# A change to a kernel

A Trainium2 kernel in raw Bass. Each change is traced through the code before it is run; then its result is given, and at the end why.

## The inputs

From the reference program:

~~~python
kernel_name = 'mk_adj_preln_d4_adj_r2_3ebd68'
~~~

The reference program's inputs, by name, type and shape:

~~~text
x: float32 [128, 64, 256]
adj: float32 [64, 64]
L0_gnn_Wq: float32 [256, 256]
L0_gnn_bq: float32 [256]
L0_gnn_Wk: float32 [256, 256]
L0_gnn_bk: float32 [256]
L0_gnn_Wv: float32 [256, 256]
L0_gnn_bv: float32 [256]
L0_gnn_Wo: float32 [256, 256]
L0_gnn_bo: float32 [256]
L1_gnn_w_qkv: float32 [256, 768]
L1_gnn_w_proj: float32 [256, 256]
L1_gnn_b_proj: float32 [256]
L1_gnn_ln_gamma: float32 [256]
L1_gnn_ln_beta: float32 [256]
L2_gnn_W: float32 [256, 256]
L2_gnn_a: float32 [512, 1]
L2_gnn_beta: float32 [1]
L3_gnn_w3_w: float32 [256, 512]
L3_gnn_w3_b: float32 [256]
L3_gnn_u3_w: float32 [256, 256]
L3_gnn_u3_b: float32 [256]
L3_gnn_w4_w: float32 [256, 512]
L3_gnn_w4_b: float32 [256]
L3_gnn_w5_w: float32 [256, 512]
L3_gnn_w5_b: float32 [256]
L3_gnn_u5_w: float32 [256, 256]
L3_gnn_u5_b: float32 [256]
~~~

## The kernel

This version passes the check below. Parts that the changes do not touch are left out, as marked.

~~~python
import concourse.bass as bass
from concourse import mybir
from contextlib import ExitStack
import numpy as np
F32 = mybir.dt.float32
F32R = mybir.dt.float32r
ALU = mybir.AluOpType
ACT = mybir.ActivationFunctionType
AX = mybir.AxisListType
B, N, D = 128, 64, 256
HEADS = 8
HD = D // HEADS
P = 128
# ... lines 14 to 16 left out
CT = 4
CW = CT * P
CHUNKS = TILES // CT
FT = D // P
BANK = 512
STEPS = 3
MASKED = -3e38
def wait(eng, sem, count):
    if not isinstance(count, int) or count > 0:
        eng.wait_ge(sem, count)
# ... lines 27 to 41 left out
def f32(ap):
    return ap.bitcast(F32)
# ... lines 44 to 55 left out
class Parts:
    def __init__(self, plan, name, shape, at=None):
        size = -(-4 * int(np.prod(shape[1:])) // 32) * 32
        self.hi = plan.put(name + "_hi", shape, F32R, at)
        self.lo = plan.put(name + "_lo", shape, F32R, None if at is None else at + size)
def product(pe, out, stationary, moving, begins=True, ends=True):
    terms = []
    for s, m in zip(stationary, moving):
        terms += [(s[0], m[0]), (s[0], m[1]), (s[1], m[0])]
    for n, (s, m) in enumerate(terms):
        last = pe.matmul(out, s, m, start=(begins and n == 0),
                         stop=(ends and n == len(terms) - 1))
    return last
def pair(parts, *index):
    return parts.hi[index], parts.lo[index]
# ... lines 71 to 74 left out
def network(nc, x, ident, psum, layers, a, out):
    scores, ring = psum
    high = scores
    R = P // HD
    T = 2 * CHUNKS
    SCALE = float(np.float32(1.0) / np.sqrt(np.float32(HD)))
    GROUPS = CHUNKS // 2
    HALVES = 2 * STEPS
    WX = D + 2
    with Phase(nc) as ctx:
        plan = Plan(nc)
        def sb(name, shape, dt=F32, at=None):
            return plan.put(name, shape, dt, at)
        def sem(name):
            return ctx.semaphore(nc, name)
# ... lines 90 to 126 left out
        o_n = sb("o_n", [P, 2, CT, D])
        w_stage = sb("later_w", [P, 3, FT, 2 * D])
        b_stage = sb("later_b", [P, 5, FT])
        w_ext = sb("w_ext", [P, FT, D + 2])
        a_rows = sb("a_rows", [P, 2, D])
        g_beta = sb("g_beta", [P, 1])
# ... lines 133 to 138 left out
        wa2 = Parts(plan, "wa2", [P, FT, P], start["stage"] + 8256)
# ... lines 140 to 147 left out
        att = sb("att", [P, CT, 2, N], F32, at_w1 + 6176)
        attT = sb("attT", [P, CT, P], F32, at_w1 + 8224)
        beta_ident = sb("beta_ident", [P, P], F32, at_w1 + 10272)
        adjT = sb("adjT", [P, P], F32, at_w1 + 10784)
        g_hn = sb("g_hn", [P, CT, D], F32, start["hn"])
        g_hT = Parts(plan, "g_hT", [P, FT, CW], start["hT_hi"])
        h0 = [sb("h0_a", [P, FT, CW], F32, start["qT"]), sb("h0_b", [P, FT, CW], F32, start["kT"])]
        r_hn = [sb(f"r_hn_{q}", [P, CT, D], F32, start["s"] + 4096 * n) for n, q in enumerate("ab")]
        hw_next = sb("hw_next", [P, CT, WX], F32, start["s"] + 8192)
        hu = sb("hu", [P, FT, CW], F32, start["s"] + 8192)
        r = sb("r", [P, FT, CW], F32, start["s"] + 12288)
# ... lines 159 to 165 stand in the diff
                self.stats = sb(f"{tag}_stats", [P, CT, 6], F32, at)
                self.mean_var = sb(f"{tag}_mean_var", [P, CT, 2], F32, at + 96)
# ... lines 168 to 176 left out
        gn, rn = Norm("g", start["beta"]), Norm("r", start["beta"] + 256)
# ... lines 178 to 198 left out
        xT_ready = sem("xT_ready")
# ... lines 200 to 206 left out
        s_masked = sem("s_masked")
# ... lines 208 to 227 left out
        x_final = sem("x_final")
# ... lines 229 to 237 left out
        att_cleared = sem("att_cleared")
        wa_steps = sem("wa_steps")
        gw_hi_ready = sem("gw_hi_ready")
        gw_lo_ready = sem("gw_lo_ready")
        beta_ident_ready = sem("beta_ident_ready")
# ... lines 243 to 250 left out
        g_xT_ready = sem("g_xT_ready")
        g_hT_hi_ready = sem("g_hT_hi_ready")
        g_hT_lo_ready = sem("g_hT_lo_ready")
        hw_ready = sem("hw_ready")
        hw_copied = sem("hw_copied")
        s2_ready = sem("s2_ready")
# ... lines 257 to 270 left out
        x_plus_pos = sem("x_plus_pos")
        g_x_done = sem("g_x_done")
        r_xT_ready = sem("r_xT_ready")
# ... lines 274 to 276 left out
        hu_copied = sem("hu_copied")
# ... lines 278 to 296 left out
        h0_hi_ready = sem("h0_hi_ready")
# ... lines 298 to 374 left out
        with nc.Block() as block:
# ... lines 376 to 415 left out
            def _(pool):
# ... lines 417 to 441 left out
                def shift(i, par, r):
                    pool.wait_ge(s_max, i * R + r + 1)
                    sr = s[:, par, r, :, :, :].rearrange("p t m k -> p (t m) k")
                    pool.tensor_tensor(sr, sr, mx[:, r, :].unsqueeze(2).to_broadcast([P, CT * 2, N]),
                                       ALU.subtract).then_inc(s_shifted, 1)
                def normalise(i, par, r):
                    pool.wait_ge(p_rtotal, i * R + r + 1)
                    sr = s[:, par, r, :, :, :].rearrange("p t m k -> p (t m) k")
                    pool.tensor_tensor(sr, sr, rtotal[:, r, :].unsqueeze(2).to_broadcast([P, CT * 2, N]),
                                       ALU.mult).then_inc(p_ready, 1)
                def beta_to_x(i, lay):
                    if in_second(i - 1, lay):
                        pool.wait_ge(hn_ready, i)
                        if in_second(i - 2, lay):
                            pool.wait_ge(x_plus_beta, 16 * (i - 1 - CHUNKS))
                        pool.dma_start(x_of(i - 1, lay, 0, CT), beta_less_one[:], accum_op=ALU.add)\
                            .then_inc(x_plus_beta, 16)
                def o_to_x(i, par, lay):
# ... lines 460 to 467 left out
                def scale(i, par, lay):
                    if in_second(i - 3, lay):
                        pool.wait_ge(o_n_ready, i - 3 - CHUNKS + 1)
                        pool.tensor_tensor(o_n[:, 1 - par, :, :], o_n[:, 1 - par, :, :],
                                           gamma[:].unsqueeze(1).to_broadcast([P, CT, D]),
                                           ALU.mult).then_inc(o_scaled, 1)
                def body(i, par, lay):
# ... lines 475 to 482 stand in the diff
                    if in_first(i - 1, lay):
                        if isinstance(i, int) and i == 1:
# ... lines 485 to 498 left out
                def norm(ln, c, q):
# ... lines 500 to 509 left out
                def g_shift(c):
                    pool.wait_ge(e_max, c + 1)
                    pool.tensor_tensor(e[:], e[:], g_mx[:].unsqueeze(2).to_broadcast([P, CT, N]),
                                       ALU.subtract).then_inc(e_shifted, 1)
                def group(g):
                    norm(gn, g * 2 + 2, 0)
                    norm(gn, g * 2 + 3, 1)
                    g_shift(g * 2 + 2)
                    norm(rn, g * 2 + 2, 0)
                    g_shift(g * 2 + 3)
# ... lines 520 to 544 stand in the diff
            def _(act):
                def normalise(i, par, lay):
                    act.wait_ge(rstd_ready, i + 3)
                    if exists(i + 1):
                        wait(act, xT_ready, (i + 2) * FT)
                    for t in range(CT):
                        last = act.activation(hn[:, t:t + 1, :], x_of(i + 2, lay, t, 1), ACT.Relu,
                                              bias=shift_by[:, par, t:t + 1], scale=rstd[:, par, t:t + 1])
                    last.then_inc(hn_ready, 1)
# ... lines 554 to 557 left out
                def copy_projection(c, n, dst, lay):
                    for m in range(FT):
                        act.wait_ge(qk_ready, c * 2 * FT + n * FT + m + 1)
                        bank = ring[:, (2 + m) if n == 0 else m, :]
# ... lines 562 to 566 left out
                def exponential(i, par, r):
                    act.wait_ge(s_shifted, i * R + r + 1)
                    act.activation(s[:, par, r, :, :, :], s[:, par, r, :, :, :], ACT.Exp).then_inc(p_exp, 1)
# ... lines 570 to 575 left out
                def copy_pT(i):
                    for r in range(R):
                        act.wait_ge(pT_ready, (i - 1) * R + r + 1)
                        act.activation(pT[:, r, :, :].rearrange("p t q -> p (t q)"), ring[:, r, :],
                                       ACT.Copy).then_inc(pT_copied, 1)
# ... lines 581 to 592 left out
                def o_high(c):
                    for g in range(2):
                        act.wait_ge(oT_ready, c * 2 + g + 1)
                        act.activation(
                            oT.hi[:].rearrange("p m (t g q) -> p g t m q", t=CT, g=2)[:, g],
                            ring[:, g, :].rearrange("p (t m q) -> p t m q", t=CT, m=FT),
                            ACT.Copy).then_inc(oT_hi_ready, 1)
                def weight_high(n):
# ... lines 601 to 603 left out
                    act.activation(wT[mats[n]].hi[:], prep_bank(n).rearrange("p (k o) -> p k o", k=FT), ACT.Copy,
                                   scale=0.5 if mats[n] == "u5" else 1.0).then_inc(wT_hi_ready, 1)
                def body(i, par, lay):
                    if exists(i - 1):
# ... lines 608 to 613 stand in the diff
                            exponential(i, par, r)
                    if exists(i - 1):
                        o_high(i - 1)
# ... lines 617 to 622 stand in the diff
                            act.wait_ge(wa_steps, 2)
                            act.activation(g_w.hi[:], w_ext[:], ACT.Copy).then_inc(gw_hi_ready, 1)
# ... lines 625 to 637 left out
                    if exists(i + 2):
# ... lines 639 to 644 stand in the diff
                        act.activation(parts[0]["o"].hi[:], stage[:, 3, :, :], ACT.Copy).then_inc(w_hi_ready, 1)
                        act.activation(bv_rows[:], col_bias[:, 2, :].unsqueeze(2).to_broadcast([P, FT, P]), ACT.Copy)\
# ... lines 647 to 652 left out
                def norm_rows(ln, dst, c, q, read=None):
# ... lines 654 to 656 left out
                    if read is not None:
                        wait(act, *read)
                    for t in range(CT):
                        last = act.activation(dst[:, t:t + 1, :], rows_of(c, t, 1), ACT.Relu,
                                              bias=ln.shift_by[:, q, t:t + 1], scale=ln.rstd[:, q, t:t + 1])
# ... lines 662 to 671 stand in the diff
                def g_exponential(c):
                    act.wait_ge(e_shifted, c + 1)
                    act.activation(e[:], e[:], ACT.Exp).then_inc(e_exp, 1)
                def graph_out(c, psum=ring, bank=2):
                    wait(act, g_x_done, c)
                    for g in range(2):
                        act.wait_ge(y_ready, c * 2 + g + 1)
                        act.activation(y_neg[:, 2 * g:2 * g + 2, :], psum[:, bank + g, :].rearrange("p (t c) -> p t c", t=2),
# ... lines 680 to 690 stand in the diff
                        for q in range(2):
# ... lines 692 to 716 left out
                    if not s.last:
                        for m in range(FT):
                            act.wait_ge(agg_ready, n * FT + m + 1)
                            act.activation(agg.hi[:, m, :], high[:, m, :], ACT.Copy).then_inc(agg_hi_ready, 1)
                    if not s.first:
                        for m in range(FT):
                            act.wait_ge(hv_ready, (n - 1) * FT + m + 1)
                            act.activation(hv[:, m, :], high[:, 2 + m, :], ACT.Tanh, bias=bias[:, 2, m:m + 1])\
                                .then_inc(hv_done, 1)
# ... lines 726 to 733 stand in the diff
                        if not s.first:
# ... lines 735 to 743 left out
                    if s.graph_a is not None:
                        copy_hw(s.graph_a, 2)
                        copy_hw(s.graph_a, 3)
                    if s.graph_b is not None:
# ... lines 748 to 789 stand in the diff
                def carry(sm, count):
# ... lines 791 to 821 left out
                def mask_and_max(i, par, r, lay):
                    dve.wait_ge(s_ready, i + 1)
                    dve.scalar_tensor_tensor(
                        sr(par, r), scores[:, r, :].rearrange("p (a k) -> p a k", k=N), SCALE,
                        masks[layer_of(i, lay)][:].unsqueeze(1).to_broadcast([P, CT * 2, N]),
                        ALU.mult, ALU.add).then_inc(s_masked, 1)
                    dve.wait_ge(s_masked, i * R + r + 1)
                    dve.reduce_max(mx[:, r, :], sr(par, r), AX.X).then_inc(s_max, 1)
                def sums(i, par, r):
                    dve.wait_ge(p_exp, i * R + r + 1)
                    dve.reduce_sum(total[:, r, :], sr(par, r), AX.X).then_inc(p_total, 1)
                    dve.wait_ge(p_total, i * R + r + 1)
                    dve.reciprocal(rtotal[:, r, :], total[:, r, :]).then_inc(p_rtotal, 1)
# ... lines 835 to 860 left out
                def o_stats(i, par, lay):
                    if in_second(i - 2, lay):
                        c = i - 2
                        dve.wait_ge(x_done, c * 2 + 2)
                        o_norm_stats(c, c - CHUNKS, par)
                def final_sum(i, par, lay):
                    if in_second(i - 4, lay):
                        c = i - 4
                        dve.wait_ge(o_scaled, c - CHUNKS + 1)
                        dve.wait_ge(x_plus_o, 16 * (c - CHUNKS + 1))
                        xc = x_of(c, lay, 0, CT)
                        dve.tensor_tensor(xc, xc, o_n[:, par, :, :], ALU.add).then_inc(x_final, 1)
# ... lines 873 to 912 left out
                def body(i, par, lay):
# ... lines 914 to 935 left out
                    if exists(i):
                        for r in range(R):
# ... lines 938 to 945 stand in the diff
                            .then_inc(bias_ready, 1)
                    if isinstance(i, int) and i == CHUNKS - 3:
                        split_low(1, range(len(names)))
                    if isinstance(i, int) and i == -1:
                        dve.wait_ge(small_loaded, 16 * len(small))
                        dve.tensor_scalar(mask_step[:], adj2[:], -1.0, 1.0, ALU.mult, ALU.add).then_inc(mask_steps, 1)
# ... lines 952 to 959 left out
                def rows_stats(ln, c, written=None):
                    if not isinstance(c, int):
                        dve.wait_ge(ln.ready, 1)
                    wait(dve, ln.ready, c)
# ... lines 964 to 971 left out
                        last = dve.bn_aggr(ln.mean_var[:, t, :], ln.stats[:, t, :])
# ... lines 973 to 982 stand in the diff
                    dve.wait_ge(hw_copied, (c + 1) * CT)
                    for g in range(2):
                        rows = slice(g * N, (g + 1) * N)
# ... lines 986 to 990 left out
                    dve.scalar_tensor_tensor(e_lrelu[:], e[:], ALPHA, e[:], ALU.mult, ALU.max).then_inc(e_leaky, 1)
# ... lines 992 to 996 left out
                def graph_attention(c):
# ... lines 998 to 1008 left out
                def copy_attT(c, psum=ring, bank=2):
                    wait(dve, y_ready, c * 2)
                    dve.wait_ge(attT_ready, c + 1)
                    dve.tensor_tensor(attT[:], psum[:, bank, :].rearrange("p (t q) -> p t q", q=P),
                                      beta_ident[:].unsqueeze(1).to_broadcast([P, CT, P]), ALU.add)\
                        .then_inc(attT_copied, 1)
                def graph_out(c, psum=ring, bank=2):
                    for g in range(2):
                        dve.wait_ge(y_read, c * 2 + g + 1)
                        xc = rows_of(c, 2 * g, 2)
                        dve.scalar_tensor_tensor(xc, psum[:, bank + g, :].rearrange("p (t c) -> p t c", t=2), 0.0, xc,
                                                 ALU.max, ALU.add).then_inc(x_plus_pos, 1)
                    dve.wait_ge(x_plus_pos, c * 2 + 2)
# ... lines 1022 to 1031 stand in the diff
                        dve.wait_ge(final_ready, c * 2 + q + 1)
                        xc = rows_of(c, 2 * q, 2)
# ... lines 1034 to 1046 left out
                def half(s):
                    n = s.n
                    if not s.first:
                        dve.wait_ge(r_done, n * FT)
                        dve.scalar_tensor_tensor(r[:], r[:], 1.0, s.h_before()[:], ALU.add, ALU.mult).then_inc(rh_done, 1)
                        dve.wait_ge(rh_hi_ready, n)
                        dve.tensor_tensor(rhp.lo[:], r[:], f32(rhp.hi[:]), ALU.subtract).then_inc(rh_lo_ready, 1)
# ... lines 1054 to 1057 left out
                    if not s.last:
                        for m in range(FT):
# ... lines 1060 to 1065 stand in the diff
                        rows_stats(gn, s.graph_stats)
                    if not s.first:
# ... lines 1068 to 1073 left out
                    if not s.last:
                        dve.wait_ge(hu_copied, (n + 1) * FT)
# ... lines 1076 to 1083 stand in the diff
                            dve.tensor_tensor(hp[s.other].lo[:, m, :], h[s.other][:, m, :],
                                              f32(hp[s.other].hi[:, m, :]), ALU.subtract).then_inc(h_lo_ready, 1)
                    if not s.last:
# ... lines 1087 to 1147 stand in the diff
                    return [pair(parts_, slice(None), k, slice(m * P, (m + 1) * P)) for k in range(FT)]
                hT_moving = [pair(hT, slice(None), k, slice(None)) for k in range(FT)]
                def scores_of(i):
                    for t in range(CT):
                        for g in range(2):
                            tok = slice(t * P + g * N, t * P + (g + 1) * N)
                            for m in range(2):
                                for r in range(R):
                                    rows = slice(r * HD, (r + 1) * HD)
# ... lines 1157 to 1160 left out
                def rows_product(stationary, weight, bank, g, signal, hT_split=None):
                    for t in (2 * g, 2 * g + 1):
                        if hT_split is not None and t % 2 == 1:
                            pe.wait_ge(hT_lo_ready, hT_split)
                        stat = [pair(stationary, slice(None), k, slice(t * P, (t + 1) * P)) for k in range(FT)]
# ... lines 1166 to 1168 left out
                def scores_piece(i):
                    pe.wait_ge(qk_copied, (i + 1) * 2 * FT)
                    wait(pe, s_masked, i * R)
                    if isinstance(i, int) and i == 1:
# ... lines 1173 to 1178 stand in the diff
                    for r in range(R):
                        if exists(i):
# ... lines 1181 to 1186 left out
                        pe.wait_ge(p_ready, c * R + r + 1)
# ... lines 1188 to 1235 left out
                def later_weights(i):
                    if i == CHUNKS - 1:
                        pe.wait_ge(halves_added, 1)
                        pe.wait_ge(s_masked, (i + 1) * R)
                        weight_transposes(0)
                        weight_transposes(1)
# ... lines 1242 to 1247 stand in the diff
                        weight_transposes(3)
                        weight_transposes(4)
                def body(i, par, lay):
# ... lines 1251 to 1262 left out
                    if exists(i + 1):
                        c = i + 1
                        own = parts[layer_of(c, lay)]
                        for n, name in enumerate(("q", "k")):
# ... lines 1267 to 1272 left out
                            for m in range(FT):
# ... lines 1274 to 1278 left out
                                    pe.wait_ge(oT_lo_ready, (i - 1) * 2 + m + 1)
                                product(pe, ring[:, (2 + m) if n == 0 else m, :], columns(own[name], m), hT_moving)\
# ... lines 1281 to 1286 stand in the diff
                    if isinstance(i, int) and i == 0:
                        pe.wait_ge(w_loaded[3], 16)
                        pe.wait_ge(bv_spread, 1)
                        wait(pe, s_masked, R)
# ... lines 1291 to 1294 left out
                def moving(parts_):
                    return [pair(parts_, slice(None), k, slice(None)) for k in range(FT)]
                def transposes(rows, psum, bank, signal):
                    for f in range(FT):
                        for t in range(CT):
# ... lines 1300 to 1308 stand in the diff
                def graph_s2(c, psum=ring, bank=2):
                    pe.wait_ge(hw_copied, c * CT + 3)
                    product(pe, psum[:, bank, :], moving(wa2), moving(g_hT)).then_inc(s2_ready, 1)
                def graph_attT(c, psum=ring, bank=2):
                    pe.wait_ge(att_ready, c + 1)
                    for t in range(CT):
                        last = pe.transpose(psum[:, bank, t * P:(t + 1) * P],
                                            att[:, t, :, :].rearrange("p g j -> p (g j)"), ident[:])
                    last.then_inc(attT_ready, 1)
                def graph_aggregate(c, psum=ring, bank=2, src=hw):
                    pe.wait_ge(attT_copied, c + 1)
                    for g in range(2):
                        for t in (2 * g, 2 * g + 1):
# ... lines 1322 to 1330 stand in the diff
                        if s.step > 0:
                            pe.wait_ge(h_done, (n - 1) * FT)
# ... lines 1333 to 1354 left out
                        if s.after_b is not None:
                            pe.wait_ge(x_plus_pos, (s.after_b + 1) * 2)
                        for m in range(FT):
                            product(pe, ring[:, 2 + m, :], columns(wT["u3"], m), moving(hp[s.me])).then_inc(hu_ready, 1)
                        if s.step > 0:
                            pe.wait_ge(tok_copied, (s.later - 1) * 2)
                        if s.graph_a is not None:
                            if s.step == 0:
                                pe.wait_ge(r_added, n * FT)
                            graph_rows(s.graph_a)
# ... lines 1365 to 1371 stand in the diff
                            for t in range(CT):
                                last = pe.matmul(high[:, m, t * P:(t + 1) * P], rows[:, t, m * P:(m + 1) * P],
                                                 adjT[:], start=True, stop=True)
                            last.then_inc(agg_ready, 1)
                    if not s.first:
                        pe.wait_ge(rh_lo_ready, n)
                        for m in range(FT):
                            product(pe, high[:, 2 + m, :], columns(wT["u5"], m), moving(rhp), begins=False)\
# ... lines 1380 to 1387 stand in the diff
                        graph_product(s.graph_a, 1)
                    if s.graph_b is not None:
                        graph_attT(s.graph_b)
                    if not s.last:
# ... lines 1392 to 1394 left out
                        for m in range(FT):
                            product(pe, ring[:, m, :], columns(wT["w4"], m), moving(agg)).then_inc(r_ready, 1)
                    if s.graph_a is not None:
                        for t in (2, 3):
                            pe.wait_ge(hw_copied, s.graph_a * CT + t - 1)
# ... lines 1400 to 1405 stand in the diff
                    if s.graph_a is not None:
                        graph_s2(s.graph_a)
                    if s.leaves is not None:
                        pe.wait_ge(h_done, n * FT)
                        if s.enters is not None:
                            pe.wait_ge(h0_lo_ready, (s.enters + 1) * FT)
                        elif not s.last:
                            pe.wait_ge(hu_copied, (n + 1) * FT)
# ... lines 1414 to 1421 left out
                            last.then_inc(final_ready, 1)
# ... lines 1423 to 1461 stand in the diff
        x = ctx.enter_context(nc.sbuf_tensor("x", [P, TILES, D], F32))
        ident = ctx.enter_context(nc.sbuf_tensor("ident", [P, P], F32))
        scores = ctx.enter_context(nc.psum_tensor("scores", [P, 4, BANK], F32))
        ring = ctx.enter_context(nc.psum_tensor("ring", [P, 4, BANK], F32))
        ident_steps = ctx.enter_context(nc.semaphore("ident_steps"))
        ctx.enter_context(nc.allow_non_contiguous_dma(reason="small transposed and replicated loads"))
        with nc.Block() as block:
            @block.gpsimd
            def _(pool):
                pool.memset(ident[:], 0.0).then_inc(ident_steps, 1)
# ... lines 1472 to 1475 left out
        def rows(ap):
# ... lines 1477 to 1479 left out
        first = dict(adj=adj, wq=rows(a["L0_gnn_Wq"]), wk=rows(a["L0_gnn_Wk"]), wv=rows(a["L0_gnn_Wv"]),
                     wo=rows(a["L0_gnn_Wo"]), bq=a["L0_gnn_bq"], bk=a["L0_gnn_bk"], bv=a["L0_gnn_bv"],
                     bo=a["L0_gnn_bo"])
# ... lines 1483 to 1506 left out
~~~

## The check

Each version is built for the chip and then run in the instruction-level simulator with its race detector on. The run must end, and the outputs must be finite and agree with the reference within bounds. A version can fail by a data race, a semaphore race, a deadlock, NaN or inf, wrong values, a read of memory that it has not written, or a refusal by the build. The simulator fills memory that was never written with NaN and refuses most reads of bytes that still belong to an earlier tile.

## Change 1, to the kernel above

~~~diff
--- before.py
+++ after.py
@@ -159,7 +159,7 @@
         hp = [Parts(plan, "hp_a", [P, FT, CW], start["v"]), Parts(plan, "hp_b", [P, FT, CW], start["oT_hi"])]
         agg = Parts(plan, "agg", [P, FT, CW], start["pT"])
         rhp = Parts(plan, "rhp", [P, FT, CW], start["o"])
-        h = [sb(f"h_{q}", [P, FT, CW], F32, start["o_n"] + 4096 * n) for n, q in enumerate("ab")]
+        h = [sb("h_a", [P, FT, CW], F32, start["w1o_hi"]), sb("h_b", [P, FT, CW], F32, start["o_n"])]
         hv = sb("hv", [P, FT, CW], F32, start["beta_less_one"])
         class Norm:
             def __init__(self, tag, at):
@@ -475,8 +475,6 @@
                     norms(i, par, lay)
                     if isinstance(i, int) and i == T - 2:
                         norm(gn, 0, 0)
-                    if isinstance(i, int) and i == T - 1:
-                        norm(gn, 1, 1)
                     if exists(i):
                         shift(i, par, 0)
                         shift(i, par, 1)
@@ -520,25 +518,40 @@
                     norm(rn, g * 2 + 3, 1)
                 norms(-2, 0, 0)
                 iterations(pool, body)
-                body(T - 1, 1, 1)
+                norms(T - 1, 1, 1)
+                norm(gn, 1, 1)
                 pool.wait_ge(v_ready, T * 2)
+                pool.memset(att[:], 0.0).then_inc(att_cleared, 1)
                 pool.memset(adjT[:], 0.0).then_inc(adj_cleared, 1)
-                pool.memset(att[:], 0.0).then_inc(att_cleared, 1)
+                shift(T - 1, 1, 0)
+                shift(T - 1, 1, 1)
+                g_shift(0)
+                beta_to_x(T - 1, 1)
+                o_to_x(T - 1, 1, 1)
+                shift(T - 1, 1, 2)
+                shift(T - 1, 1, 3)
+                scale(T - 1, 1, 1)
+                for q in range(R):
+                    normalise(T - 1, 1, q)
+                norm(rn, 0, 0)
                 norms(T, 0, 1)
                 beta_to_x(T, 1)
                 o_to_x(T, 0, 1)
-                g_shift(0)
-                scale(T, 0, 1)
                 g_shift(1)
-                norm(rn, 0, 0)
                 norms(T + 1, 1, 1)
                 o_to_x(T + 1, 1, 1)
-                scale(T + 1, 1, 1)
-                norm(rn, 1, 1)
+                scale(T, 0, 1)
                 norms(T + 2, 0, 1)
                 o_to_x(T + 2, 0, 1)
+                norm(rn, 1, 1)
+                norm(gn, 2, 0)
+                scale(T + 1, 1, 1)
                 scale(T + 2, 0, 1)
-                group(0)
+                norm(gn, 3, 1)
+                g_shift(2)
+                norm(rn, 2, 0)
+                g_shift(3)
+                norm(rn, 3, 1)
                 with pool.Fori(1, GROUPS - 1) as g:
                     group(g)
             @block.scalar
@@ -608,6 +621,8 @@
                         copy_pT(i)
                     if exists(i + 1):
                         split_high(i + 1)
+                    if isinstance(i, int) and i == T - 2:
+                        graph_normalise(0, 0)
                     o_normalise(i, par, lay)
                     if exists(i):
                         for r in range(R - 1):
@@ -617,6 +632,8 @@
                     if exists(i):
                         exponential(i, par, R - 1)
                     if isinstance(i, int):
+                        if i == T - 2:
+                            graph_high(0, high)
                         if i == CHUNKS - 1:
                             weight_high(0)
                             weight_high(1)
@@ -639,6 +656,9 @@
                         normalise(i, par, lay)
                     if exists(i + 1):
                         copy_projection(i + 1, 1, kT, lay)
+                        if isinstance(i, int) and i == T - 2:
+                            for t in range(CT):
+                                copy_hw(0, t, high, 2)
                         copy_v(i + 1, 1 - par)
                     if isinstance(i, int) and i == -1:
                         act.wait_ge(w_loaded[3], 16)
@@ -662,10 +682,10 @@
                     last.then_inc(ln.hn_ready, 1)
                 def graph_normalise(c, q):
                     norm_rows(gn, g_hn, c, q, (g_xT_ready, c * FT))
-                def graph_high(c, psum=ring):
+                def graph_high(c, psum=ring, bank=0):
                     for f in range(FT):
                         act.wait_ge(g_xT_ready, c * FT + f + 1)
-                        act.activation(g_hT.hi[:, f, :], psum[:, f, :], ACT.Copy).then_inc(g_hT_hi_ready, 1)
+                        act.activation(g_hT.hi[:, f, :], psum[:, bank + f, :], ACT.Copy).then_inc(g_hT_hi_ready, 1)
                 def copy_hw(c, t, psum=ring, bank=2, dst=hw):
                     act.wait_ge(hw_ready, c * CT + t + 1)
                     act.activation(dst[:, t, :], psum[:, bank + t % 2, 0:WX], ACT.Copy).then_inc(hw_copied, 1)
@@ -680,11 +700,11 @@
                                        ACT.Relu, scale=-1.0).then_inc(y_read, 1)
                     act.wait_ge(y_read, c * 2 + 2)
                     act.activation(y_neg[:], y_neg[:], ACT.Exp, scale=-1.0).then_inc(y_exp_ready, 1)
-                def enter(c, me, psum=ring):
+                def enter(c, me, psum=ring, bank=2):
                     for f in range(FT):
                         act.wait_ge(r_xT_ready, c * FT + f + 1)
-                        act.activation(hp[me].hi[:, f, :], psum[:, 2 + f, :], ACT.Copy)
-                        act.activation(h0[me][:, f, :], psum[:, 2 + f, :], ACT.Copy).then_inc(h0_hi_ready, 1)
+                        act.activation(hp[me].hi[:, f, :], psum[:, bank + f, :], ACT.Copy)
+                        act.activation(h0[me][:, f, :], psum[:, bank + f, :], ACT.Copy).then_inc(h0_hi_ready, 1)
                 def half(s):
                     n = s.n
                     if s.step > 0:
@@ -726,8 +746,10 @@
                     if s.graph_a is not None:
                         copy_hw(s.graph_a, 0)
                         copy_hw(s.graph_a, 1)
-                    if s.enters is not None:
+                    if s.enters is not None and not s.first:
                         enter(s.enters, s.other)
+                    if s.first:
+                        o_normalise(T + 1, 1, 1)
                     if s.norm is not None and s.k == 4:
                         norm_rows(rn, r_hn[0], s.norm, 0, (agg_ready, (n - 3) * FT))
                     for m in range(FT):
@@ -748,42 +770,40 @@
                         graph_out(s.graph_b)
                     if s.norm is not None and s.k == 5:
                         norm_rows(rn, r_hn[1], s.norm, 1, (agg_ready, (n - 3) * FT))
+                    if s.first:
+                        graph_out(1, high, 2)
+                        norm_rows(rn, r_hn[1], 1, 1)
+                        enter(1, 1)
                     if s.graph_norm is not None:
                         graph_normalise(s.graph_norm, 0 if s.k == 0 else 1)
+                    if s.first:
+                        o_normalise(T + 2, 0, 1)
                 for n in range(3):
                     if n == 1:
                         normalise(-2, 0, 0)
                     act.wait_ge(w_loaded[n], 16)
                     act.activation(parts[0][names[n]].hi[:], stage[:, n, :, :], ACT.Copy).then_inc(w_hi_ready, 1)
                 iterations(act, body)
-                act.wait_ge(xT_ready, T * FT)
-                graph_normalise(0, 0)
                 copy_pT(T - 1)
                 o_normalise(T - 1, 1, 1)
-                for q in range(R - 1):
-                    exponential(T - 1, 1, q)
-                graph_high(0, high)
+                exponential(T - 1, 1, 0)
+                exponential(T - 1, 1, 1)
+                g_exponential(0)
+                graph_normalise(1, 1)
                 o_high(T - 2)
-                exponential(T - 1, 1, R - 1)
-                graph_normalise(1, 1)
+                exponential(T - 1, 1, 2)
+                exponential(T - 1, 1, 3)
+                graph_high(1, high, 2)
+                graph_out(0, high, 0)
+                copy_pT(T)
                 for t in range(CT):
-                    copy_hw(0, t, high, 2)
-                copy_pT(T)
-                graph_high(1, high)
+                    copy_hw(1, t, high, 2, hw_next)
+                norm_rows(rn, r_hn[0], 0, 0)
+                o_high(T - 1)
+                g_exponential(1)
+                enter(0, 0, high, 0)
                 o_normalise(T, 0, 1)
-                g_exponential(0)
-                o_high(T - 1)
-                for t in range(CT):
-                    copy_hw(1, t, high, 0, hw_next)
-                graph_out(0, high, 2)
-                g_exponential(1)
-                norm_rows(rn, r_hn[0], 0, 0)
-                graph_out(1, high, 0)
-                enter(0, 0, high)
-                o_normalise(T + 1, 1, 1)
                 act.wait_ge(b_ready, 5)
-                norm_rows(rn, r_hn[1], 1, 1)
-                o_normalise(T + 2, 0, 1)
                 halves(act, half)
             @block.vector
             def _(dve):
@@ -938,8 +958,12 @@
                             sums(i, par, r)
                     if isinstance(i, int):
                         later_weights(i)
+                    if isinstance(i, int) and i == T - 2:
+                        graph_low(0, high)
                     o_stats(i, par, lay)
                     final_sum(i, par, lay)
+                    if isinstance(i, int) and i == T - 2:
+                        rows_stats(gn, 1, x_final)
                     if isinstance(i, int) and i == 0:
                         dve.wait_ge(bias_product, 1)
                         dve.tensor_tensor(out_bias[0][:], out_bias[0][:], scores[:, 0, 0:D], ALU.add)\
@@ -973,10 +997,10 @@
                     last.then_inc(ln.stats_ready, 1)
                 def recurrence_stats(c):
                     rows_stats(rn, c, g_x_done)
-                def graph_low(c, psum=ring):
+                def graph_low(c, psum=ring, bank=0):
                     for f in range(FT):
                         dve.wait_ge(g_hT_hi_ready, c * FT + f + 1)
-                        dve.tensor_tensor(g_hT.lo[:, f, :], psum[:, f, :], f32(g_hT.hi[:, f, :]),
+                        dve.tensor_tensor(g_hT.lo[:, f, :], psum[:, bank + f, :], f32(g_hT.hi[:, f, :]),
                                           ALU.subtract).then_inc(g_hT_lo_ready, 1)
                 def graph_scores(c, psum=ring, bank=2, src=hw):
                     dve.wait_ge(s2_ready, c + 1)
@@ -1022,10 +1046,10 @@
                     dve.wait_ge(y_exp_ready, c + 1)
                     xc = rows_of(c, 0, CT)
                     dve.tensor_tensor(xc, xc, y_neg[:], ALU.add).then_inc(g_x_done, 1)
-                def enter(c, me, psum=ring):
+                def enter(c, me, psum=ring, bank=2):
                     for f in range(FT):
                         dve.wait_ge(h0_hi_ready, c * FT + f + 1)
-                        dve.tensor_tensor(hp[me].lo[:, f, :], psum[:, 2 + f, :], f32(hp[me].hi[:, f, :]),
+                        dve.tensor_tensor(hp[me].lo[:, f, :], psum[:, bank + f, :], f32(hp[me].hi[:, f, :]),
                                           ALU.subtract).then_inc(h0_lo_ready, 1)
                 def leave(c):
                     for q in range(2):
@@ -1060,6 +1084,8 @@
                             dve.wait_ge(agg_hi_ready, n * FT + m + 1)
                             dve.tensor_tensor(agg.lo[:, m, :], high[:, m, :], f32(agg.hi[:, m, :]),
                                               ALU.subtract).then_inc(agg_lo_ready, 1)
+                    if s.first:
+                        copy_attT(1, high, 2)
                     if s.stats is not None:
                         recurrence_stats(s.stats)
                     if s.graph_stats is not None:
@@ -1076,8 +1102,11 @@
                         for m in range(FT):
                             dve.wait_ge(r_ready, n * FT + m + 1)
                             dve.tensor_tensor(r[:, m, :], ring[:, m, :], hu[:, m, :], ALU.add).then_inc(r_added, 1)
-                    if s.enters is not None:
+                    if s.enters is not None and not s.first:
                         enter(s.enters, s.other)
+                    if s.first:
+                        graph_out(1, high, 2)
+                        recurrence_stats(1)
                     if not s.first and s.before_step < STEPS - 1:
                         for m in range(FT):
                             dve.wait_ge(h_hi_ready, (s.later - 1) * FT + m + 1)
@@ -1087,61 +1116,60 @@
                         for m in range(FT):
                             dve.wait_ge(z_ready, n * FT + m + 1)
                             dve.tensor_tensor(z[:, m, :], high[:, m, :], hu[:, m, :], ALU.add).then_inc(z_added, 1)
+                    if s.first:
+                        enter(1, 1)
                     if s.graph_a is not None:
                         graph_scores(s.graph_a)
                     if s.graph_b is not None:
                         graph_out(s.graph_b)
                     if s.leaves is not None:
                         leave(s.leaves)
-                def first_half(s):
+                def half_and_rest(s):
                     half(s)
                     if s.first:
+                        final_sum(T + 1, 1, 1)
+                    if isinstance(s.n, int) and s.n == 1:
                         final_sum(T + 2, 0, 1)
                         final_sum(T + 3, 1, 1)
                         dve.wait_ge(x_final, CHUNKS)
                 x_stats(0, 0)
                 split_low(0, range(3))
                 iterations(dve, body)
-                rows_stats(gn, 1, x_final)
-                for q in range(3):
-                    mask_and_max(T - 1, 1, q, 1)
+                mask_and_max(T - 1, 1, 0, 1)
+                mask_and_max(T - 1, 1, 1, 1)
+                graph_scores(0, high, 0)
+                mask_and_max(T - 1, 1, 2, 1)
+                dve.wait_ge(att_cleared, 1)
+                dve.tensor_scalar(beta_ident[:], ident[:], g_beta[:, 0:1], None, ALU.mult).then_inc(beta_ident_ready, 1)
+                graph_attention(0)
+                mask_and_max(T - 1, 1, 3, 1)
+                dve.wait_ge(beta_ident_ready, 1)
+                copy_attT(0, high, 0)
                 take_first(T - 1, 1, 1)
-                mask_and_max(T - 1, 1, 3, 1)
+                sums(T - 1, 1, 0)
+                sums(T - 1, 1, 1)
+                graph_out(0, high, 0)
+                sums(T - 1, 1, 2)
+                sums(T - 1, 1, 3)
+                recurrence_stats(0)
                 take_out(T - 3, 1, 1, 1)
                 o_low(T - 2)
-                sums(T - 1, 1, 0)
-                sums(T - 1, 1, 1)
-                graph_low(0, high)
-                sums(T - 1, 1, 2)
-                sums(T - 1, 1, 3)
+                graph_low(1, high, 2)
                 o_stats(T - 1, 1, 1)
-                final_sum(T - 1, 1, 1)
-                dve.tensor_scalar(beta_ident[:], ident[:], g_beta[:, 0:1], None, ALU.mult).then_inc(beta_ident_ready, 1)
-                graph_scores(0, high, 2)
-                graph_low(1, high)
                 take_first(T, 0, 1)
                 take_out(T - 2, 1, 0, 1)
-                dve.wait_ge(att_cleared, 1)
-                graph_attention(0)
+                o_stats(T, 0, 1)
+                final_sum(T - 1, 1, 1)
+                graph_scores(1, high, 2, hw_next)
                 o_low(T - 1)
-                dve.wait_ge(beta_ident_ready, 1)
-                copy_attT(0, high, 2)
-                graph_scores(1, high, 0, hw_next)
-                graph_out(0, high, 2)
-                recurrence_stats(0)
+                graph_attention(1)
                 take_first(T + 1, 1, 1)
                 take_out(T - 1, 1, 1, 1)
-                graph_attention(1)
-                copy_attT(1, high, 0)
+                enter(0, 0, high, 0)
+                o_stats(T + 1, 1, 1)
                 final_sum(T, 0, 1)
-                graph_out(1, high, 0)
-                enter(0, 0, high)
-                o_stats(T, 0, 1)
-                recurrence_stats(1)
-                o_stats(T + 1, 1, 1)
-                final_sum(T + 1, 1, 1)
-                dve.wait_ge(x_final, CHUNKS - 2)
-                halves(dve, first_half)
+                dve.wait_ge(x_final, CHUNKS - 4)
+                halves(dve, half_and_rest)
             @block.tensor
             def _(pe):
                 def columns(parts_, m):
@@ -1173,6 +1201,9 @@
                         pe.wait_ge(bias_ready, 1)
                     if isinstance(i, int) and i in (CHUNKS, CHUNKS + 1, CHUNKS + 3):
                         pe.wait_ge(wT_lo_ready, {CHUNKS: 2, CHUNKS + 1: 3, CHUNKS + 3: 5}[i])
+                    if isinstance(i, int) and i == T - 1:
+                        pe.wait_ge(g_hT_lo_ready, FT)
+                        pe.wait_ge(hw_copied, CT)
                     scores_of(i)
                 def p_transposes(i, par):
                     c = i - 1
@@ -1242,6 +1273,9 @@
                     if i == CHUNKS:
                         pe.wait_ge(s_masked, (i + 1) * R)
                         weight_transposes(2)
+                    if i == T - 2:
+                        pe.wait_ge(s_masked, (i + 1) * R)
+                        graph_rows(0, high)
                     if i == CHUNKS + 2:
                         pe.wait_ge(u_loaded, 32)
                         pe.wait_ge(s_masked, (i + 1) * R)
@@ -1281,6 +1315,12 @@
                                     .then_inc(qk_ready, 1)
                         if isinstance(i, int) and i == -1:
                             pe.wait_ge(w_lo_ready, 3)
+                        if isinstance(i, int) and i == T - 2:
+                            pe.wait_ge(g_hT_lo_ready, FT)
+                            pe.wait_ge(gw_lo_ready, 2)
+                            for t in range(CT):
+                                wait(pe, hw_copied, t - 1)
+                                graph_product(0, t, high, 2)
                         for g in range(2):
                             pe.wait_ge(qk_copied, c * 2 * FT + g + 1)
                             rows_product(hT, own["v"], 2 + g, g, v_ready)
@@ -1300,9 +1340,9 @@
                             last = pe.transpose(psum[:, bank + f, t * P:(t + 1) * P], rows[:, t, f * P:(f + 1) * P],
                                                 ident[:])
                         last.then_inc(signal, 1)
-                def graph_rows(c, psum=ring):
+                def graph_rows(c, psum=ring, bank=0):
                     pe.wait_ge(gn.hn_ready, c + 1)
-                    transposes(g_hn, psum, 0, g_xT_ready)
+                    transposes(g_hn, psum, bank, g_xT_ready)
                 def graph_product(c, t, psum=ring, bank=2):
                     stat = [pair(g_hT, slice(None), k, slice(t * P, (t + 1) * P)) for k in range(FT)]
                     product(pe, psum[:, bank + t % 2, 0:WX], stat, moving(g_w)).then_inc(hw_ready, 1)
@@ -1322,9 +1362,9 @@
                             last = pe.matmul(psum[:, bank + g, (t % 2) * D:(t % 2 + 1) * D], attT[:, t, :],
                                              src[:, t, 0:D], start=True, stop=True)
                         last.then_inc(y_ready, 1)
-                def enter(c, q, psum=ring):
+                def enter(c, q, psum=ring, bank=2):
                     pe.wait_ge(rn.hn_ready, c + 1)
-                    transposes(r_hn[q], psum, 2, r_xT_ready)
+                    transposes(r_hn[q], psum, bank, r_xT_ready)
                 def half(s):
                     n = s.n
                     if not s.last:
@@ -1365,7 +1405,6 @@
                         if not s.first:
                             pe.wait_ge(z_added, n * FT)
                         if s.first:
-                            pe.wait_ge(x_plus_pos, 4)
                             pe.wait_ge(adj_loaded, 32)
                         rows = r_hn[s.me] if s.step == 0 else tok
                         for m in range(FT):
@@ -1380,8 +1419,10 @@
                                 .then_inc(hv_ready, 1)
                     if s.enters is not None or s.graph_a is not None or s.graph_b is not None:
                         pe.wait_ge(hu_copied, (n + 1) * FT)
-                    if s.enters is not None:
+                    if s.enters is not None and not s.first:
                         enter(s.enters, s.other)
+                    if s.first:
+                        graph_attT(1, high, 2)
                     if s.graph_a is not None:
                         pe.wait_ge(g_hT_lo_ready, (s.graph_a + 1) * FT)
                         graph_product(s.graph_a, 0)
@@ -1400,6 +1441,8 @@
                             graph_product(s.graph_a, t)
                     if s.graph_b is not None:
                         graph_aggregate(s.graph_b)
+                    if s.first:
+                        graph_aggregate(1, high, 2, hw_next)
                     if not s.last:
                         for m in range(FT):
                             product(pe, high[:, m, :], columns(wT["w3"], m), moving(agg)).then_inc(z_ready, 1)
@@ -1423,39 +1466,36 @@
                     if not s.last:
                         if not s.first:
                             pe.wait_ge(hv_done, n * FT)
+                        if s.first:
+                            pe.wait_ge(x_plus_pos, 4)
                         for m in range(FT):
                             product(pe, high[:, 2 + m, :], columns(wT["w5"], m), moving(agg), ends=False)
+                    if s.first:
+                        pe.wait_ge(hu_copied, FT)
+                        enter(1, 1)
                 iterations(pe, body)
                 scores_piece(T - 1)
                 p_transposes(T - 1, 1)
+                pe.wait_ge(s_masked, (T - 1) * R + 1)
+                graph_s2(0, high, 0)
                 o_products(T - 1, 1)
-                pe.wait_ge(s_masked, (T - 1) * R + 2)
-                graph_rows(0, high)
                 values(T - 1, 1)
-                pe.wait_ge(g_hT_lo_ready, FT)
-                pe.wait_ge(gw_lo_ready, 2)
+                graph_attT(0, high, 0)
                 pe.wait_ge(s_masked, T * R)
-                for t in range(CT):
-                    wait(pe, hw_copied, t - 1)
-                    graph_product(0, t, high, 2)
-                graph_s2(0, high, 2)
+                graph_rows(1, high, 2)
+                graph_aggregate(0, high, 0)
                 p_transposes(T, 0)
-                graph_rows(1, high)
-                o_products(T, 1)
-                values(T, 0)
-                graph_attT(0, high, 2)
                 pe.wait_ge(g_hT_lo_ready, 2 * FT)
                 for t in range(CT):
                     if t >= 2:
                         pe.wait_ge(hw_copied, CT + t - 1)
-                    graph_product(1, t, high, 0)
-                graph_s2(1, high, 0)
-                graph_aggregate(0, high, 2)
+                    graph_product(1, t, high, 2)
+                o_products(T, 1)
+                graph_s2(1, high, 2)
+                values(T, 0)
                 o_products(T + 1, 1)
-                graph_attT(1, high, 0)
-                graph_aggregate(1, high, 0, hw_next)
                 pe.wait_ge(x_plus_pos, 2)
-                enter(0, 0, high)
+                enter(0, 0, high, 0)
                 halves(pe, half)
 def build(nc, a, out):
     with ExitStack() as ctx:
~~~

### Trace

1. Hunks, in order.
- `h_a` moves to `start["w1o_hi"]`, and `h_b` to `start["o_n"]`.
- Pool: `norm(gn, 1, 1)` leaves the body. The tail is `body(T-1)` unrolled, with `g_shift`, `norm` and `scale` interleaved; `group(0)` is unrolled.
- Act, body `T-2`: gains `graph_normalise(0,0)`, `graph_high(0, high)` and four `copy_hw(0, t, high, 2)`.
- Act, helpers and tail: `graph_high` and `enter` take a bank; the tail is reordered; the first half takes over `graph_out(1)`, `norm_rows(rn, r_hn[1])` and two `o_normalise`, and runs `enter(1,1)` later.
- DVE: `graph_low(0)` and `rows_stats(gn,1)` go into body `T-2`. The tail is reordered. `copy_attT(1)`, `graph_out(1)` and `recurrence_stats(1)` go into the first half, where `enter(1,1)` now comes later. The final sums are spread over halves 0 and 1.
- PE: `graph_rows(0)` and the products of chunk 0 go into body `T-2`. Chunk 0's graph work uses banks 0/1 of `high`, chunk 1's uses 2/3. `graph_attT(1, high, 2)` and `graph_aggregate(1, high, 2, hw_next)` go into the first half, and `enter(1,1)` moves to its end. The wait `x_plus_pos, 4` moves to the end of that half.

2. Sizes. TILES is left out. With B*N = 8192 tokens and P = 128 it would be 64, so CHUNKS = 16 and T = 32. `h_a` is 2*512*4 = 4096 bytes.

3. Does `h_a` overwrite weights still in use? If `w1o` is hi and lo of 2048 bytes each, `h_a` covers exactly that pair. Its reader is `o_products`, whose last call `o_products(T + 1, 1)` precedes `halves(pe, half)`. `h_a` gets its first values for the previous half in half 1, behind PE results. The Trainium skill states that matmuls complete in program order, so those results follow the weight reads. The layout line for `w1o` is left out; nothing printed contradicts this.

4. Does `h_b` on `o_n[:, 0]` meet a late reader? `final_sum(T + 2, 0, 1)` reads `o_n[:, 0]` after half 1, then `dve.wait_ge(x_final, CHUNKS)` follows. `h_b` belongs to the odd half, hence is produced in half 2. The shift of the pair by one buffer accounts for this.

5. Body `T-2`: does `copy_hw(0, ...)` clobber a weight? The offset of `hw` is left out. The act code runs it after `copy_projection(i + 1, 1, kT, lay)`, which waits `qk_ready` up to 31*4+4, so all q and k products of the last chunk are complete. `scores_of(T-1)` has the added waits `g_hT_lo_ready, FT` and `hw_copied, CT`, so banks 0..3 of `high` are read out first.

6. Tail, PE against DVE: can `graph_s2(0, high, 0)` overwrite scores unread? It waits `s_masked, (T - 1) * R + 1`, that is 125, reached by `mask_and_max(T-1, 1, 0, 1)`. Bank 0 has then been read. `graph_aggregate(0, high, 0)` takes banks 0 and 1, after `s_masked, T * R` = 128. `graph_rows(1, high, 2)` has the same wait.

7. Is there a cycle in the tail? DVE `graph_attention(0)` needs `e_exp` 1; act gives it after exponentials 0 and 1, which need `shift` 0 and 1; pool then does `g_shift(0)`, which needs `e_max` from `graph_scores(0, high, 0)`, earlier on DVE. `att_cleared` comes before these shifts on pool. `copy_attT(0)` needs PE past `values(T-1, 1)`, whose waits are left out. No cycle shows in the printed lines.

8. The riskiest move is `hw_next`, now read inside half 0. Its place: `start["s"] + 8192`, shape [P, 4, 258], bytes 8192 to 12320 of `s`. The same region carries `hu` at `start["s"] + 8192`, bytes 8192 to 12288, and `r` from 12288. Before the change `graph_aggregate(1, high, 0, hw_next)` was issued ahead of `halves`, so `hu` came later. Does a line now keep `hu` behind the aggregate?

9. PE in half 0: the products into `ring[:, 2 + m, :]` increment `hu_ready`. Then `if s.enters is not None or ...: pe.wait_ge(hu_copied, (n + 1) * FT)` waits for 2. The added guard `s.enters is not None and not s.first` suggests that `enters` is set here. Even without that, DVE's `dve.wait_ge(hu_copied, (n + 1) * FT)` and the new `pe.wait_ge(hu_copied, FT)` show `hu` is filled in half 0. `graph_attT(1, high, 2)` comes after that wait, `graph_aggregate(1, high, 2, hw_next)` later still. So the aggregate multiplies with `hu` values where `hw` of chunk 1 should be. Nothing restores `hw_next`. On a chip that alone would give finite wrong rows for chunk 1; the simulator refuses most such reads.

10. Is there also an unordered pair? The aggregate reads `src[:, t, 0:D]`; for t = 3 the elements are 774 to 1029. Elements 1024 to 1029 lie at bytes 12288 to 12311, which are `r[:, 0, 0:6]`. DVE writes them in half 0: `dve.wait_ge(r_ready, n * FT + m + 1)`, then `dve.tensor_tensor(r[:, m, :], ring[:, m, :], hu[:, m, :], ALU.add).then_inc(r_added, 1)`. On PE the `r_ready` products are issued before the aggregate, so the DVE write may start while the aggregate has not run.

11. Which wait could order them? `graph_aggregate` waits only `attT_copied, c + 1` = 2. That increment comes from `copy_attT(1, high, 2)`, placed on DVE before the `r` adds, so it says nothing about them. Between the `r_ready` products and the aggregate, the printed PE lines wait only on `hw_copied` of `graph_a`, an act increment. The wait `r_added, n * FT` earlier is zero at n = 0. In the other direction, the `r` adds wait `r_ready` and `hu_copied`, neither raised after the aggregate. The DVE write of `r` and the PE read of `hw_next` are therefore unordered; the Trainium skill says engines run in parallel and synchronise only through semaphores.

12. Other places. `graph_out(1, high, 2)` on act and DVE goes through `y_ready` and `y_read`; `w5` products into `high[:, 2 + m]` wait `x_plus_pos, 4`, so banks 2/3 are drained. `r_hn[1]` at `s` + 4096 is free after `p_transposes(T-1, 1)`. `enter(1, 1)` uses ring 2/3 after `hu_copied, FT`. `copy_hw(1, ..., hw_next)` follows `p_transposes(T, 0)` on PE through `hw_ready`, so chunk 31's p is already read.

13. Weighing. Two faults share one cause: `hw_next` outlives its slot. The overwrite by `hu` appears ordered and would surface as a refused read of bytes that now belong to `hu`. The `r` write against the aggregate's read is unordered on every schedule, and the race detector would meet it during the run, before any comparison. The forecast is a data race, with a refused read as the alternative.

Verdict before the run: it fails with a data race (chance of passing: 4 in 100).

### Result

The version failed with a data race.

~~~text
RaceCondition: Single-core race (core 0)
WRITE(g_hT_hi_150) without proper synchronization with prior op READ(hT_hi_108) which is PE instruction #6863, but this WRITE is only synchronized with PE instructions through #6850.
Prior Instruction I-10206 :  PE Matmult out=[dt.float32@ring_set+1536:[[2048, 128], [1, 512]]] in=[dt.float32r@hT_hi_108_set:[[1024, 128], [1, 512]], dt.float32r@w1q_lo_84_set+128:[[512, 128], [1, 128]]] start_tensor_calc=False stop_tensor_calc=False tile_size=(128, 128) tile_position=(0, 0) 
Current Instruction I-2090 : ACT Activation wait:S[g_xT_ready]>=1 out=[dt.float32r@g_hT_hi_150_set:[[1024, 128], [1, 512]]] in=[dt.float32@scores_set:[[2048, 128], [1, 512]], 0, 1, 0] func=ActivationFunctionType.Copy  update:S[g_hT_hi_ready]++1
~~~

## Trying a fix

ACT instruction I-2090, `graph_high(0, high)`, waits `g_xT_ready` 1 and writes `g_hT_hi_150`, laid on `hT_hi`. PE instruction #6863, a layer-1 q product, still reads `hT_hi_108`; the write is ordered only through #6850. The change moved this overlay into body `T - 2`, before chunk `T - 1`'s q and k products and `rows_product(hT, own["v"], ...)`. Ordering q alone would still destroy v's input. Repair needs high split, low split and graph products behind all v products, on `v_ready` `T * 2`; no free 8192-byte place is printed. Same slip: `hw_next` (`s` + 8192) must survive half 0, where `hu` and `r` overwrite it. Chunk 1's products follow `graph_aggregate(0, high, 0)`, so `hw` is free; chunk 2 is normalised only in half 0, so `hw` stays intact until the moved aggregate.

~~~diff
--- before.py
+++ after.py
@@ -633,6 +633,4 @@
                         exponential(i, par, R - 1)
                     if isinstance(i, int):
-                        if i == T - 2:
-                            graph_high(0, high)
                         if i == CHUNKS - 1:
                             weight_high(0)
@@ -657,8 +655,10 @@
                     if exists(i + 1):
                         copy_projection(i + 1, 1, kT, lay)
+                        copy_v(i + 1, 1 - par)
                         if isinstance(i, int) and i == T - 2:
+                            act.wait_ge(v_ready, T * 2)
+                            graph_high(0, high)
                             for t in range(CT):
                                 copy_hw(0, t, high, 2)
-                        copy_v(i + 1, 1 - par)
                     if isinstance(i, int) and i == -1:
                         act.wait_ge(w_loaded[3], 16)
@@ -798,5 +798,5 @@
                 copy_pT(T)
                 for t in range(CT):
-                    copy_hw(1, t, high, 2, hw_next)
+                    copy_hw(1, t, high, 2)
                 norm_rows(rn, r_hn[0], 0, 0)
                 o_high(T - 1)
@@ -959,10 +959,9 @@
                     if isinstance(i, int):
                         later_weights(i)
-                    if isinstance(i, int) and i == T - 2:
-                        graph_low(0, high)
                     o_stats(i, par, lay)
                     final_sum(i, par, lay)
                     if isinstance(i, int) and i == T - 2:
                         rows_stats(gn, 1, x_final)
+                        graph_low(0, high)
                     if isinstance(i, int) and i == 0:
                         dve.wait_ge(bias_product, 1)
@@ -1161,5 +1160,5 @@
                 o_stats(T, 0, 1)
                 final_sum(T - 1, 1, 1)
-                graph_scores(1, high, 2, hw_next)
+                graph_scores(1, high, 2)
                 o_low(T - 1)
                 graph_attention(1)
@@ -1316,4 +1315,7 @@
                         if isinstance(i, int) and i == -1:
                             pe.wait_ge(w_lo_ready, 3)
+                        for g in range(2):
+                            pe.wait_ge(qk_copied, c * 2 * FT + g + 1)
+                            rows_product(hT, own["v"], 2 + g, g, v_ready)
                         if isinstance(i, int) and i == T - 2:
                             pe.wait_ge(g_hT_lo_ready, FT)
@@ -1322,7 +1324,4 @@
                                 wait(pe, hw_copied, t - 1)
                                 graph_product(0, t, high, 2)
-                        for g in range(2):
-                            pe.wait_ge(qk_copied, c * 2 * FT + g + 1)
-                            rows_product(hT, own["v"], 2 + g, g, v_ready)
                     if isinstance(i, int) and i == 0:
                         pe.wait_ge(w_loaded[3], 16)
@@ -1443,5 +1442,5 @@
                         graph_aggregate(s.graph_b)
                     if s.first:
-                        graph_aggregate(1, high, 2, hw_next)
+                        graph_aggregate(1, high, 2)
                     if not s.last:
                         for m in range(FT):
~~~

The `v_ready` wait puts both halves of `g_hT` behind every reader of `hT`, and `graph_product` follows on PE. No printed wait before the v products needs the delayed splits, so no cycle shows. Chunk 1 in `hw` is ordered after chunk 0's aggregate through `hw_ready`. The main risk is a further hidden fault of the large reordering, in overlays such as `y_neg` or the norm buffers whose lines are left out; passing is somewhat likelier than not. Chance of passing: 57 in 100.

The patched version passed the check.

The pass confirms the patch as a whole, not each hunk; no chip ran it. It cures the overlay, keeps chunk 0's products in body `T - 2` but behind v, and gives up `hw_next` as a second buffer. The `hw` hunks were not run alone; chunk 2 being normalised "only in half 0" is a guess at left-out lines. "no free 8192-byte place is printed" is too strong: `later_w`, 12288 bytes, is printed, and whether it is idle by then rests on left-out lines.

## Why change 1 failed

The deciding rule comes from the code: bytes may not be reused before their last read. Before the change `graph_rows(0, high)` stood in PE's tail, behind every v product, so the wait on `g_xT_ready` alone protected `hT`. A chip would be harmed too (not run): the code's own order destroys v's input, and the Trainium skill says engines synchronise only through semaphores.

The trace in hindsight. The outcome was reached by a wrong cause: `hw_next`, not `g_hT`. Step 5 came closest. It examined `copy_hw` and the banks of `high` in body `T-2`, but never asked which bytes `graph_high(0, high)` writes.

Step 13 is false in "the race detector would meet it during the run": the detector stopped in body `T-2`, before any half.

The byte counts of steps 8 and 10 recount correctly (8192 to 12320; elements 774 to 1029; 12288 to 12311). The `hw_next` conflict is likely real from the printed lines, but no run showed it; the patched version lacks it, since chunk 1 now uses `hw`. Steps 2 and 3 rested on left-out lines, as did part of step 7; step 4's half parity was a guess. Step 1 is false in "Chunk 0's graph work uses banks 0/1 of `high`": `graph_product(0, t, high, 2)` writes chunk 0's products into banks 2/3.

To carry over. When work of a later phase is moved into an earlier loop body, take each buffer it writes, find the tile it was laid over, and check that every read of that tile, including reads issued later in the same body, comes first.
